# A change to a kernel

A Trainium2 kernel in Tile. Each change is traced through the code before it is run; then its result is given, and at the end why.

## The inputs

From the reference program:

~~~python
kernel_name = 'mk_adaln_d2_jaxref_r8_7e34f6'
~~~

The reference program's inputs, by name, type and shape:

~~~text
L0_attn_x: float32 [8, 256, 128]
L0_attn_W_qkv: float32 [128, 384]
L0_attn_b_qkv: float32 [384]
L0_attn_W_out: float32 [128, 128]
L0_attn_b_out: float32 [128]
L0_ffn_Wfc_s: float32 [128, 512]
L0_ffn_bfc_s: float32 [512]
L0_ffn_Wproj_s: float32 [512, 128]
L0_ffn_bproj_s: float32 [128]
L0_ffn_Wr: float32 [128, 8]
L0_ffn_Wfc: float32 [8, 128, 512]
L0_ffn_bfc: float32 [8, 512]
L0_ffn_Wproj: float32 [8, 512, 128]
L0_ffn_bproj: float32 [8, 128]
L0_c: float32 [8, 128]
L0_wmod: float32 [128, 768]
L1_attn_w_q: float32 [16, 64, 128]
L1_attn_w_k: float32 [16, 64, 128]
L1_attn_w_v: float32 [16, 64, 128]
L1_attn_w_o: float32 [128, 1024]
L1_ffn_gate_w: float32 [128, 16]
L1_ffn_gate_b: float32 [16]
L1_ffn_shared_wg: float32 [128, 64]
L1_ffn_shared_wu: float32 [128, 64]
L1_ffn_shared_wd: float32 [64, 128]
L1_ffn_experts_wg: float32 [16, 128, 64]
L1_ffn_experts_wu: float32 [16, 128, 64]
L1_ffn_experts_wd: float32 [16, 64, 128]
L1_c: float32 [8, 128]
L1_wmod: float32 [128, 768]
~~~

## The kernel

This version passes the check below. Parts that the changes do not touch are left out, as marked.

~~~python
import math
from contextlib import ExitStack
import concourse.bass as bass
import concourse.tile as tile
from concourse import mybir
from concourse.masks import make_causal_mask, make_identity
from concourse._compat import with_exitstack
F32 = mybir.dt.float32
BF16 = mybir.dt.bfloat16
I32 = mybir.dt.int32
AF = mybir.ActivationFunctionType
ALU = mybir.AluOpType
AX = mybir.AxisListType
P = 128
B, S = 8, 256
NT = B * S
TW = 512
# ... lines 18 to 25 left out
MASKED = -1e30
# ... lines 27 to 30 left out
WF, WB, WPK = FC * P, 2 * FC * P, 2 * FC * P + FC
R_MIN, R_MAX = 1e-30, 1e20
@with_exitstack
def general_path(ctx: ExitStack, tc: tile.TileContext, i: dict, out: bass.AP):
    nc = tc.nc
    const = ctx.enter_context(tc.tile_pool(name="const", bufs=1))
# ... lines 37 to 39 left out
    small = ctx.enter_context(tc.tile_pool(name="small", bufs=4))
# ... lines 41 to 69 left out
    w0p = l0.enter_context(tc.tile_pool(name="w0", bufs=1))
# ... lines 71 to 73 left out
    wout = load(w0p, "wout", nc.gpsimd)
    bout = load(w0p, "bout", nc.gpsimd)
    ident = const.tile([P, P], F32, name="ident")
# ... lines 77 to 81 left out
    eps = const.tile([P, 1], F32, name="eps")
# ... lines 83 to 106 left out
    def modulation(n):
        sc = small.tile([P, B], F32, tag="sc", name=f"sc{n}")
# ... lines 109 to 112 left out
        md = const.tile([P, 6, B], F32, tag=f"md{n}", name=f"md{n}")
# ... lines 114 to 126 left out
    md = [modulation(n) for n in range(2)]
    def layernorm(w, m, ks, kc, tag):
# ... lines 129 to 143 left out
        nt_ps = ps_b([P, TW], f"nt{tag}")
# ... lines 145 to 152 left out
    def batch_cols(tiles, b):
        return tiles[b * S // TW][:, bass.ds(b * S % TW, S)]
    def attention(pool, dh, project, scores, finish, layer):
        state = {}
        def stage_scores(b, g, part):
# ... lines 158 to 163 left out
            sc = ps_a([P, nh, nk], f"sc{tag}")
# ... lines 165 to 175 left out
        def stage_transpose(b, g, part):
# ... lines 177 to 181 left out
            pt = pool.tile([P, 4, P], F32, tag="pt", bufs=3, name=f"pt{tag}")
            evacuate(pt, tp)
            state["pt", b, g, part] = pt
        def stage_values(b, g, part):
            pt = state.pop(("pt", b, g, part))
# ... lines 187 to 274 left out
    with tc.tile_pool(name="at0", bufs=2) as ap0:
# ... lines 276 to 304 left out
        def finish0(b, osb):
            tp = ps_b([P, 2, P], f"ot0_{b}")
            for j in range(2):
                nc.tensor.transpose(tp[:, j, :], osb[:, j].rearrange("p n d -> p (n d)"), ident)
            aT = ap0.tile([P, S], F32, tag="aT", name=f"aT0_{b}")
            nc.vector.tensor_scalar(aT, tp.rearrange("p j t -> p (j t)"), bqkv[:, 2:3], None, ALU.add)
            y = ps_d([P, S], f"y0_{b}")
            nc.tensor.matmul(out=y, lhsT=wout, rhs=aT, start=True, stop=True)
            t = ap0.tile([P, S], F32, tag="t", name=f"t0_{b}")
            nc.vector.tensor_scalar(t, y, bout, md[0][:, 2, b : b + 1], ALU.add, ALU.mult)
            xb = batch_cols(x, b)
            nc.vector.tensor_tensor(xb, xb, t, ALU.add)
# ... lines 317 to 321 left out
    with tc.tile_pool(name="ff0", bufs=2) as fp0, tc.tile_pool(name="rt0", bufs=1) as rp0:
# ... lines 323 to 374 left out
    with tc.tile_pool(name="at1", bufs=2) as ap1:
# ... lines 376 to 406 left out
        def scores1(sc, b, head, part):
            nk = sc.shape[2]
            for k in range(sc.shape[1] // 2):
                c = head // 2 + k
                pair = sc[:, 2 * k : 2 * k + 2, :]
# ... lines 412 to 416 left out
        def finish1(b, osb):
            aT = ap1.tile([P, NC1, S], F32, tag="aT", name=f"aT1_{b}")
            for c in range(0, NC1, 2):
                tp = ps_b([P, 2, S], f"ot1_{b}_{c}")
                for k in range(2):
                    for j in range(2):
                        src = osb[:, j, 2 * (c + k) : 2 * (c + k) + 2, :].rearrange("p n d -> p (n d)")
                        nc.tensor.transpose(tp[:, k, bass.ts(j, P)], src, ident)
# ... lines 425 to 428 left out
            xb = batch_cols(x, b)
            nc.vector.scalar_tensor_tensor(xb, y, md[1][:, 2, b : b + 1], xb, ALU.mult, ALU.add)
        attention(ap1, D1, project1, scores1, finish1, 1)
    for w in range(NW):
        layernorm(w, md[1], 3, 4, f"1b{w}")
    with tc.tile_pool(name="ff1", bufs=3) as fp1, tc.tile_pool(name="rt1", bufs=1) as rp1:
        lg = router_logits(w1["gate_w"], E1, "1")
        pr = rp1.tile([P, NTT, E1], F32, name="pr1")
        nc.vector.tensor_tensor(pr, lg, gate_b.unsqueeze(1).to_broadcast([P, NTT, E1]), ALU.add)
        nc.scalar.activation(pr, pr, AF.Sigmoid)
        gates1 = top2_weights(rp1, pr, E1, "1")
        NP = E1 // 2
# ... lines 441 to 455 left out
        def ffn1_project(w, p, a):
# ... lines 457 to 460 left out
            if p == NP:
                t = fp1.tile([P, TW], F32, tag="t", name=f"tf1_{w}")
                nc.vector.tensor_tensor(t, h[w], outs[w], ALU.add)
                for j in range(TW // S):
                    b = w * (TW // S) + j
                    xb = batch_cols(x, b)
                    nc.vector.scalar_tensor_tensor(
                        xb, t[:, bass.ts(j, S)], md[1][:, 5, b : b + 1], xb, ALU.mult, ALU.add
                    )
                ot = ps_b([P, TW // P, P], f"ot_{w}")
                for j in range(TW // P):
                    nc.tensor.transpose(ot[:, j, :], x[w][:, bass.ts(j, P)], ident)
# ... lines 473 to 482 left out
def fast_path(ctx: ExitStack, tc: tile.TileContext, i: dict, out: bass.AP, bad: bass.AP):
    nc = tc.nc
    const = ctx.enter_context(tc.tile_pool(name="const", bufs=1))
# ... lines 486 to 488 left out
    small = ctx.enter_context(tc.tile_pool(name="small", bufs=4))
# ... lines 490 to 493 left out
    w0p = l0.enter_context(tc.tile_pool(name="w0", bufs=1))
    ap0 = l0.enter_context(tc.tile_pool(name="at0", bufs=2))
    pp_scope = ExitStack()
    pp = pp_scope.enter_context(tc.tile_pool(name="ps0", bufs=2, space=bass.MemoryType.PSUM))
# ... lines 498 to 503 left out
    TT = TW // P
# ... lines 505 to 508 left out
    cT = [load(const, "c0", nc.sync)]
# ... lines 510 to 512 left out
    cT.append(load(const, "c1", nc.sync))
# ... lines 514 to 516 left out
    wout = load(w0p, "wout", nc.sync)
    load_x(1)
    wmod.append(load(w0p, "wmod1", nc.sync))
# ... lines 520 to 523 left out
    ident = const.tile([P, P], F32, name="ident")
    make_identity(nc, ident)
    eps = const.tile([P, 1], F32, name="eps")
    nc.vector.memset(eps, EPS)
    minus_half = const.tile([P, 1], F32, name="minus_half")
    nc.vector.memset(minus_half, -0.5)
    nc.vector.memset(good, 1.0)
    allb = const.tile([P, P], BF16, name="allb")
    nc.vector.memset(allb, 1.0)
    hm = const.tile([P, H], F32, name="hm")
    nc.gpsimd.memset(hm, 1.0)
    for base, cm, step in ((0, 1, -D0), (D0 - 1, -1, D0)):
        nc.gpsimd.affine_select(
            out=hm, in_=hm, compare_op=ALU.is_ge, fill=0.0, base=base,
            pattern=[[step, H]], channel_multiplier=cm,
        )
    vm = [ap0.tile([P, 2, H // 2, 64], F32, tag=f"vm{n}", bufs=1, name=f"vm{n}") for n in range(3)]
    def clear_vm(n):
        nc.gpsimd.memset(vm[n], 0.0)
# ... lines 543 to 553 stand in the diff
        nc.gpsimd.iota(ints[:, 64:], pattern=[[0, 1]], base=0, channel_multiplier=1)
        nc.gpsimd.tensor_copy(nums, ints)
        nc.gpsimd.tensor_scalar(rank, num[:, :E1], -1.0, float(E1), ALU.mult, ALU.add)
        nc.gpsimd.memset(before, 1.0)
# ... lines 558 to 563 stand in the diff
            channel_multiplier=0,
        )
    load_x(2)
    load_x(3)
    wr = load(w0p, "wr", nc.sync)
    w1 = {n: load(w1p, n, nc.sync) for n in ("wq1", "wk1", "wv1")}
    wsh = load(w0p, "wsh", nc.sync)
    bp32 = w0p.tile([P, TT, P], F32, name="bp32")
    wds1 = w1p.tile([P, P], F32, name="wds1")
    gate_b = w1p.tile([P, E1], F32, name="gate_b")
    GB, GA, SB, CB, BG, SA, CA = range(7)
    md = [const.tile([P, 7, B], F32, tag=f"md{n}", name=f"md{n}") for n in range(2)]
    silu_c = []
# ... lines 577 to 582 stand in the diff
            nc.tensor.matmul(
                out=mp[:, what, :], lhsT=wmod[n][:, bass.ts(k, P)], rhs=silu_c[n], start=True, stop=True
            )
        m = md[n]
        nc.vector.tensor_copy(m[:, SA:, :], mp[:, SA:, :])
# ... lines 588 to 593 stand in the diff
            neg = small.tile([P, B], F32, tag="neg", name=f"neg{n}{k}")
            sign = small.tile([P, B], F32, tag="sign", name=f"sign{n}{k}")
            g = m[:, k, :]
            nc.vector.tensor_scalar(neg, g, -1.0, None, ALU.mult)
            nc.vector.tensor_scalar(sign, g, 0.0, 2.0, ALU.is_ge, ALU.mult)
# ... lines 599 to 604 stand in the diff
        nc.tensor.transpose(rp, m.rearrange("p k b -> p (k b)"), ident)
        rows = small.tile([7 * B, P], F32, tag="mrows", bufs=2, name=f"mrows{n}")
        nc.vector.tensor_copy(rows, rp)
        rd = dram.tile([7, B, P], F32, name=f"mrd{n}")
        nc.sync.dma_start(out=rd.rearrange("k b p -> (k b) p"), in_=rows)
        return rd
    def spread(t, rd, first, n):
# ... lines 612 to 616 left out
    def layernorm_steps(w, m, ks, kc, tag, ps_, tokens=None):
        measure, normalise, modulate = layernorm_parts(w, m, ks, kc, tag, ps_, tokens)
        def both():
            measure()
            normalise()
        return [both, modulate]
    def layernorm_parts(w, m, ks, kc, tag, ps_, tokens=None, tiles=range(TT)):
# ... lines 624 to 626 left out
        def measure():
            st = small.tile([P, nt, 6], F32, tag="st", name=f"st{tag}")
            mv = small.tile([P, nt, 2], F32, tag="mv", name=f"mv{tag}")
            for k, j in enumerate(tiles):
# ... lines 631 to 633 left out
            rstd = small.tile([P, nt, 1], F32, tag="rstd", name=f"rstd{tag}")
            if by_power:
                nc.vector.tensor_scalar(rstd, mv[:, :, 1:2], EPS, None, ALU.add)
                nc.gpsimd.tensor_tensor(rstd, rstd, minus_half.unsqueeze(1).to_broadcast([P, nt, 1]), ALU.pow)
            kept.extend((mv, rstd))
        def normalise():
            rstd, mv = kept.pop(), kept.pop()
            if not by_power:
                nc.scalar.activation(rstd, mv[:, :, 1:2], AF.Sqrt, bias=eps)
                nc.vector.reciprocal(rstd, rstd)
            xn = lnp.tile([P, nt, P], F32, tag="xn", name=f"xn{tag}")
            for k, j in enumerate(tiles):
                nc.vector.tensor_scalar(
                    xn[:, k, :], x[w][:, j, :], mv[:, k, 0:1], rstd[:, k, :], ALU.subtract, ALU.mult
                )
            kept.append(xn)
        def modulate():
            xn = kept[0]
            nt_ps = ps_([P, nt * P], f"nt{tag}")
            for k in range(nt):
# ... lines 654 to 659 stand in the diff
                )
            if tokens:
                tokens(w, xn)
        return [measure, normalise, modulate]
    def of_batches(rows, w):
        return rows[:, bass.ts(w, 2), :].unsqueeze(2).to_broadcast([P, 2, 2, P])
# ... lines 666 to 670 left out
    def batch_cols(tiles, b):
        return tiles[b * S // TW][:, bass.ds(b * S % TW, S)]
# ... lines 673 to 678 left out
    def causal(pt):
        nc.gpsimd.affine_select(
            out=pt, in_=pt, compare_op=ALU.is_ge, fill=0.0, base=0,
            pattern=[[0, pt.shape[1]], [1, P]], channel_multiplier=-1,
        )
# ... lines 684 to 690 left out
    def top2(*args):
        for step in top2_steps(*args):
            pass
    def top2_steps(pool, p, s12, best, tag, out_of_it=-4.0):
        shape = list(p.shape)
        ne = shape[2]
        rk = rank[:, E1 - ne :].unsqueeze(1).to_broadcast(shape)
# ... lines 698 to 700 left out
        for k in range(2):
            src = p if k == 0 else work
            nc.vector.tensor_reduce(best[:, :, k : k + 1], src, AX.X, ALU.max)
            nc.vector.tensor_tensor(eq, src, best[:, :, k : k + 1].to_broadcast(shape), ALU.is_equal)
            nc.vector.tensor_tensor(eq, eq, rk, ALU.mult)
            nc.vector.tensor_reduce(top, eq, AX.X, ALU.max)
            nc.vector.tensor_tensor(s12[:, :, k, :], rk, top.to_broadcast(shape), ALU.is_equal)
            if k == 0:
                nc.vector.scalar_tensor_tensor(work, s12[:, :, 0, :], out_of_it, p, ALU.mult, ALU.add)
                yield
    class Sorted:
        def __init__(self, pool, tag, ne, nt, nd):
# ... lines 713 to 720 left out
            self.yidx = pool.tile([P, nt, 2], I32, name=f"yidx{tag}")
            self.rowi = pool.tile([P, nd], I32, name=f"rowi{tag}")
            self.widx = pool.tile([P, nd], I32, name=f"widx{tag}")
# ... lines 724 to 732 left out
        def clear(self, zero):
            m = zero.shape[1]
            self.fill = nc.sync.dma_start(
                out=self.xs.rearrange("(p a) c -> p (a c)", p=P).rearrange("p (n m) -> p n m", m=m),
                in_=zero.unsqueeze(1).to_broadcast([P, self.ne * self.cap // m, m]),
            ).ins
            self.scatters = []
        def place(self, *args):
            for _ in self.place_steps(*args):
                pass
        def place_steps(self, first, nt, tokens, ps_):
# ... lines 744 to 755 left out
            yield
            rk = ps_(shape, f"rk{self.tag}_{n}")
            nc.tensor.matmul(out=rk, lhsT=before, rhs=m, start=True, stop=False)
            for k in range(1, nt):
                nc.tensor.matmul(out=rk, lhsT=allb, rhs=mz[:, 3 - k : 3 - k + nt, :], start=False, stop=False)
            nc.tensor.matmul(out=rk, lhsT=allb, rhs=seen.unsqueeze(1).to_broadcast(shape), start=False, stop=True)
            at = self.tmp(shape, "at")
            nc.vector.tensor_tensor(at, rk, self.region.unsqueeze(1).to_broadcast(shape), ALU.add)
            pick = self.tmp([P, nt, 2, ne], "pick")
            nc.vector.tensor_tensor(pick, s, at.unsqueeze(2).to_broadcast([P, nt, 2, ne]), ALU.mult)
            slot = self.slot[:, bass.ds(first, nt)]
            nc.vector.tensor_reduce(slot, pick, AX.X, ALU.add)
            idx = self.tmp([P, nt, 2], "idx", I32)
            nc.vector.tensor_copy(idx, slot)
            for j in range(nt):
                for k in range(2):
                    yield
                    self.apart(nc.gpsimd.indirect_dma_start(
                        out=self.xs[:, :], out_offset=bass.IndirectOffsetOnAxis(ap=idx[:, j, k : k + 1], axis=0),
                        in_=tokens()[:, j, :], in_offset=None,
                    ).ins)
        def apart(self, ins):
            group = f"scatters{self.tag}"
            if len(self.scatters) + 1 < 2 * self.nt:
                if self.scatters:
                    tc.declare_no_dep(ins, group=group, reason="different rows")
                    tc.add_manual_dep(ins, self.fill.name, WAIT, reason="rows are cleared first")
# ... lines 783 to 786 left out
            self.scatters.append(ins)
        def tables(self, *args):
            for _ in self.tables_steps(*args):
                pass
        def tables_steps(self, ps_, rows):
# ... lines 792 to 800 left out
            nc.vector.tensor_tensor(
                more, cnt.unsqueeze(2).to_broadcast([P, ne, nm]), steps.unsqueeze(1).to_broadcast([P, ne, nm]),
# ... lines 803 to 808 left out
            nc.vector.tensor_tensor(
                t8, lower[:, :ne, :ne], nmore.rearrange("p e o -> p o e").to_broadcast([P, ne, ne]), ALU.mult
# ... lines 811 to 814 left out
            nc.vector.scalar_tensor_tensor(
                begin, first_r, float(-P), self.region.unsqueeze(1), ALU.mult, ALU.add
# ... lines 817 to 819 left out
            nc.vector.tensor_tensor(
                on_, tiles.unsqueeze(2).to_broadcast([P, nd, ne]), first_r.to_broadcast([P, nd, ne]), ALU.is_ge
# ... lines 822 to 824 left out
            nc.vector.tensor_tensor(on_, on_, begin.to_broadcast([P, nd, ne]), ALU.mult)
# ... lines 826 to 833 left out
            if rows:
# ... lines 835 to 839 left out
            yield
# ... lines 841 to 845 left out
            nc.vector.tensor_tensor(
                picks, s12, self.region.unsqueeze(1).unsqueeze(1).to_broadcast(shape), ALU.mult
            )
            nc.vector.tensor_reduce(q, picks, AX.X, ALU.add)
            yield
            jump = once([P, 1, ne], "jump")
            nc.vector.tensor_scalar(jump, self.region.unsqueeze(1), -float(P) / cap, None, ALU.mult)
            nc.vector.scalar_tensor_tensor(jump, first_r, float(P), jump, ALU.mult, ALU.add)
            nc.vector.tensor_scalar(jump, jump, float((ne - 1) * P), None, ALU.add)
            nc.vector.tensor_tensor(picks, s12, jump.unsqueeze(1).to_broadcast(shape), ALU.mult)
            jumps = once([P, nt, 2], "jumps")
            nc.vector.tensor_reduce(jumps, picks, AX.X, ALU.add)
            yield
# ... lines 859 to 886 left out
    measure, normalise, modulate = layernorm_parts(0, md[0], SA, CA, "0a0", ps_ln)
    measure()
    modulation(0)
    jm = ap0.tile([P, 4], F32, bufs=1, name="jm")
    nc.vector.tensor_reduce(jm, hm.rearrange("p (g j) -> p j g", j=4), AX.X, ALU.add)
    nc.vector.tensor_scalar(jm, jm, 1.0 / math.sqrt(D0), None, ALU.mult)
    normalise()
# ... lines 894 to 900 stand in the diff
        hb = batch_cols(h, b)
        qk = ps_ln([P, 2, S], f"qk0_{b}")
        for k in range(2):
            nc.tensor.matmul(out=qk[:, k, :], lhsT=wqkv[:, bass.ts(k, P)], rhs=hb, start=True, stop=True)
        qm = ap0.tile([P, 4, S], F32, tag="qm", name=f"qm0_{b}")
        k = ap0.tile([P, S], F32, tag="k", name=f"k0_{b}")
        nc.scalar.activation(k, qk[:, 1, :], AF.Identity, bias=bqkv[:, 1:2])
        for j in range(4):
            nc.scalar.activation(
                qm[:, j, :], qk[:, 0, :], AF.Identity, bias=jb[:, j : j + 1], scale=jm[:, j : j + 1]
            )
        st0["qk", b] = qm, k
    def project_v0(b):
        hb = batch_cols(h, b)
# ... lines 915 to 919 left out
        nc.vector.tensor_tensor(
            vm[b % 3].rearrange("p k a (m c) -> p k (a m) c", m=2)[:, :, :, 0:D0],
            vp.rearrange("p k (h d) -> p k h d", d=D0),
            bv.rearrange("p (h d) -> p h d", d=D0).unsqueeze(1).to_broadcast([P, 2, H, D0]), ALU.add,
        )
    def scores0(b, u, between):
        qm, k = st0["qk", b]
        pt = ap0.tile([P, 4, 512], F32, tag="pt", bufs=4, name=f"pt0_{b}_{u}")
        cols = bass.ts(u // 2, P)
        for half in range(2):
            sc = pp.tile([P, 2, 512], F32, tag="s", name=f"sc0_{b}_{u}_{half}")
            for n in range(2):
                r = bass.ts(2 * half + n, 32)
# ... lines 933 to 946 stand in the diff
        st0["pt", b, u] = pt
    def values0(b, u):
        v = vm[b % 3]
        pt = st0.pop(("pt", b, u))
        if u == 0:
            st0["o", b] = pp.tile([P, 2, S], F32, tag="o", name=f"o0_{b}")
        o = st0["o", b]
        for n in range(2 if u < 2 else 4):
            j = 2 * u + n if u < 2 else n
            for g in range(4):
                q = bass.ds(0, S) if u < 2 else bass.ds(P, P)
                nc.tensor.matmul(
                    out=o[bass.ts(g, 32), j // 2, q], lhsT=v[:, u // 2, 2 * g + j // 2, bass.ds(24 * (j % 2), 32)],
                    rhs=pt[:, g, bass.ts(n, S if u < 2 else P)],
                    start=(u == 0 and n == 0), stop=(u == 2 and n == 3), skip_group_check=True,
                )
    def normalise0(b):
        o = st0.pop(("o", b))
        ot = ap0.tile([P, 2, S // 32, 32], F32, tag="ot", bufs=1, name=f"ot0_{b}")
        nc.vector.transpose(ot.rearrange("p s k c -> p (s k c)"), o.rearrange("p s q -> p (s q)"))
        r = rs0[:, b]
        nc.vector.reciprocal(r, ot[:, :, :, 16:18])
        at = ap0.tile([P, S // 32, 2, 2, D0], F32, tag="t", name=f"at0_{b}")
        for s in range(2):
            nc.vector.tensor_tensor(
                at[:, :, s], ot[:, s, :, 0:16].rearrange("p k (m d) -> p k m d", m=2),
                r[:, s].unsqueeze(3).to_broadcast([P, S // 32, 2, D0]), ALU.mult,
            )
        aT = ap0.tile([P, S], F32, tag="aT", name=f"aT0_{b}")
        nc.vector.transpose(aT, at.rearrange("p k s m d -> p (k s m d)"))
        st0["aT", b] = aT
    def add_bias(w):
        nc.vector.tensor_tensor(by_batch(x[w]), by_batch(x[w]), of_batches(mdb0[:, BG - 1], w), ALU.add)
    def finish0(b):
        aT = st0.pop(("aT", b))
        xb = batch_tokens(b)
        shape = [P, 2, P]
        y = ps_ln(shape, f"y0_{b}")
        for j in range(2):
            nc.tensor.matmul(
                out=y[:, j, :], lhsT=aT[:, bass.ts(j, P)], rhs=mdb0[:, GA - 1, b, :], start=True, stop=True
            )
# ... lines 989 to 995 stand in the diff
    def norm0(bs):
        kept = []
        name = f"0b{bs[0]}"
        def tokens():
            ht = tokens0[bs] = ap0.tile([P, 2 * bs[1], P], F32, tag="ht", bufs=2, name=f"ht{name}")
            nc.gpsimd.tensor_tensor(by_batch(ht), by_batch(kept[0]), rows_of_span(mdb0[:, CB - 1], bs), ALU.mult)
            nc.gpsimd.tensor_tensor(by_batch(ht), by_batch(ht), rows_of_span(mdb0[:, SB - 1], bs), ALU.add)
        first = 2 * (bs[0] % 2)
        return [
            *layernorm_parts(
                bs[0] // 2, md[0], SB, CB, name, ps_ln, lambda w, xn: kept.append(xn),
                range(first, first + 2 * bs[1]),
            ),
            tokens,
        ]
    def route0(bs):
        nt = 2 * bs[1]
        first = 2 * bs[0]
        ts = bass.ds(first, nt)
        name = f"0_{bs[0]}"
        shape = [P, nt, E0]
        lg = ps_ln(shape, f"lg{name}")
        for j in range(nt):
            c = bass.ts((first + j) % TT, P)
            nc.tensor.matmul(out=lg[:, j, :], lhsT=h[bs[0] // 2][:, c], rhs=wr, start=True, stop=True)
        s = z0.s12[:, ts]
        yield from top2_steps(ap0, lg, s, g12[:, ts], name, -1e30)
        yield from z0.place_steps(first, nt, lambda: tokens0[bs], ps_ln)
    def gates0(first, nt):
        ts = bass.ds(first, nt)
        g = g12[:, ts]
        name = f"g0_{first}"
        th = ap0.tile([P, nt, 1], F32, tag="red", name=f"th{name}")
        nc.vector.tensor_tensor(th, g[:, :, 0:1], g[:, :, 1:2], ALU.subtract)
        nc.scalar.activation(th, th, AF.Tanh, scale=0.5)
        yield
        nc.vector.tensor_scalar(g[:, :, 0:1], th, 0.5, 0.5, ALU.mult, ALU.add)
        nc.vector.tensor_scalar(g[:, :, 1:2], th, -0.5, 0.5, ALU.mult, ALU.add)
        pick = ap0.tile([P, nt, 2, E0], F32, tag="pickg", bufs=1, name=f"pick{name}")
        nc.vector.tensor_tensor(pick, z0.s12[:, ts], g.unsqueeze(3).to_broadcast([P, nt, 2, E0]), ALU.mult)
        nc.vector.tensor_tensor(gates[:, ts, 0:E0], pick[:, :, 0, :], pick[:, :, 1, :], ALU.add)
    hid0 = {}
    def shared_hidden0(w):
        for _ in shared_hidden_steps0(w):
            pass
    def shared_hidden_steps0(w):
        hs = hid0[w] = ap0.tile([P, FC, TW], F32, tag="pt", bufs=4, name=f"hs0_{w}")
        for half in range(FC // 2):
            hp = pp.tile([P, 2, TW], F32, tag="s", name=f"hp0_{w}_{half}")
            for k in range(2):
                c = 2 * half + k
                nc.tensor.matmul(out=hp[:, k, :], lhsT=wsh[:, bass.ts(c, P)], rhs=h[w], start=True, stop=True)
            for k in range(2):
                c = 2 * half + k
                nc.scalar.activation(
                    hs[:, c, :], hp[:, k, :], AF.Gelu_apprx_tanh, bias=wsh[:, WB + c : WB + c + 1]
                )
            yield
    def turn_gates0(w):
        gp = ps_ln([P, P], f"gp0_{w}")
        nc.tensor.transpose(gp, gates[:, bass.ts(w, TT), :].rearrange("p j e -> p (j e)"), ident)
        gT = hid0["g", w] = ap0.tile([P, P], F32, tag="gT", bufs=2, name=f"gT0_{w}")
        nc.vector.tensor_copy(gT, gp)
    def shared_project0(w):
        for _ in shared_project_steps0(w):
            pass
    def shared_project_steps0(w):
        hs, gT = hid0.pop(w), hid0.pop(("g", w))
        y = hid0["y", w] = pp.tile([P, TT, P], F32, tag="o", name=f"ysh_{w}")
        for j in range(TT):
# ... lines 1066 to 1071 left out
            yield
    def shared_add0(w):
        t = ap0.tile([P, TT, P], F32, tag="hst", bufs=3, name=f"sh_{w}")
        nc.vector.tensor_tensor(by_batch(t), by_batch(hid0.pop(("y", w))), of_batches(gb0, w), ALU.mult)
        if w == 2:
            yield
# ... lines 1078 to 1081 left out
    def fetch_weights0(n):
        tag, bufs = places[n % 5]
        wt = tl["w", n] = ap0.tile([P, WPK], F32, tag=tag, bufs=bufs, name=f"wt_{n}")
# ... lines 1085 to 1088 left out
    def fetch_rows0(n):
        xg = tl["x", n] = ap0.tile([P, P], F32, tag="xg", bufs=6, name=f"xg_{n}")
# ... lines 1091 to 1096 left out
    def turn0(n):
        xT_ps = ps_ln([P, P], f"xT_{n}")
        nc.tensor.transpose(xT_ps, tl.pop(("x", n)), ident)
        xT = tl["xT", n] = ap0.tile([P, P], F32, tag="xT", bufs=2, name=f"xTs_{n}")
        nc.vector.tensor_copy(xT, xT_ps)
    def hidden0(n):
        xT, wt = tl.pop(("xT", n)), tl["w", n]
        hp = pp.tile([P, FC, P], F32, tag="s", name=f"hp_{n}")
        hs = tl["hs", n] = ap0.tile([P, FC, P], F32, tag="hst", bufs=3, name=f"hst_{n}")
        for c in range(FC):
            nc.tensor.matmul(out=hp[:, c, :], lhsT=wt[:, bass.ts(c, P)], rhs=xT, start=True, stop=True)
        for c in range(FC):
            nc.scalar.activation(hs[:, c, :], hp[:, c, :], AF.Gelu_apprx_tanh, bias=wt[:, WB + c : WB + c + 1])
    def tile_project0(n):
# ... lines 1111 to 1116 left out
        tag, bufs = (("aT", 2), ("k", 2))[n % 2]
        ysb = ap0.tile([P, P], F32, tag=tag, bufs=bufs, name=f"ysb_{n}")
# ... lines 1119 to 1124 left out
    def combine0(pool, b):
# ... lines 1126 to 1131 left out
        nc.vector.tensor_tensor(t, t, gb0[:, b : b + 1, :].to_broadcast([P, 2, P]), ALU.mult)
        xb = batch_tokens(b)
        nc.vector.tensor_tensor(xb, xb, t, ALU.add)
    early, ends, behind = {}, {}, {}
    def at(n, *steps):
        early.setdefault(n, []).extend(steps)
    def at_end(n, *steps):
        ends.setdefault(n, []).extend(steps)
    def at_head(n, head, step):
        behind.setdefault(n, {}).setdefault(head, []).append(step)
    def one(steps):
        return lambda: next(steps, None)
    def apart_on_gpsimd():
        nc.gpsimd.memset(most, P - 0.5)
    def scatter(go, times):
        for _ in range(times):
            apart_on_gpsimd()
# ... lines 1149 to 1188 stand in the diff
    clear_vm(1)
    other_constants()
    zero = ap0.tile([P, 512], F32, tag="hst", bufs=3, name="zero")
    nc.gpsimd.memset(zero, 0.0)
    clear_vm(2)
    z0 = Sorted(xp, "0", E0, NTT, (2 * NT - 2) // P)
    z1 = Sorted(xp, "1", E1, 3 * TT, ND1)
    gates = ap0.tile([P, NTT, 32], F32, bufs=1, name="gates")
    rs0 = ap0.tile([P, B, 2, S // 32, 2], F32, bufs=1, name="rs0")
    wst = []
    def set_up():
        rd0 = rows_of(0, md[0])
        spread(mdb0, rd0, GA, 4)
        spread(gb0.unsqueeze(1), rd0, GB, 1)
# ... lines 1203 to 1209 left out
        for e in range(E0 - 3):
            wst.append(ap0.tile([P, WPK], F32, bufs=1, name=f"wst{e}"))
# ... lines 1212 to 1214 left out
    rd1 = []
    for n in range(N0):
# ... lines 1217 to 1220 left out
        if u == 1 and b + 1 < B:
            project0(b + 1)
            project_v0(b + 1)
        for step in early.pop(n, ()):
            step()
        if n > 1:
# ... lines 1227 to 1242 stand in the diff
        fetch_weights0(n)
    hides[0]()
    finish0(B - 1)
    norm7[0]()
    go6()
    turn_gates0(0)
    hides[0]()
    norm7[1]()
    go6()
# ... lines 1252 to 1262 stand in the diff
    go7()
    scatter(go6, 4)
    hides[1]()
    go7()
    scatter(go7, 4)
    turn_gates0(1)
    hides[1]()
    one(shared_add0(0))()
    for n in range(6):
        fetch_rows0(n)
    tables = one(z0.tables_steps(ps_ln, True))
    for _ in range(4):
# ... lines 1275 to 1283 left out
    one(shared_add0(1))()
    for _ in range(4):
        projects[2]()
    turn0(0)
    last_add = one(shared_add0(2))
# ... lines 1289 to 1305 left out
    for j in range(2):
        gather0(ap0, 0, j)
    shared_hidden0(3)
    shared_project0(3)
    combine0(ap0, 0)
    for step in layernorm_parts(0, md[1], SA, CA, "1a0", ps_ln, tiles=range(2)):
        step()
    one(shared_add0(3))()
# ... lines 1314 to 1316 left out
    lp = l1.enter_context(tc.tile_pool(name="l1", bufs=2))
    dp1 = l1.enter_context(tc.tile_pool(name="rd1", bufs=2, space=bass.MemoryType.DRAM))
    pp = l1.enter_context(tc.tile_pool(name="ps1", bufs=2, space=bass.MemoryType.PSUM))
# ... lines 1320 to 1325 left out
    on = lp.tile([P, 4, 32], F32, bufs=1, name="on")
# ... lines 1327 to 1332 left out
    def project_qk1(b, u):
        hb = batch_cols(h, b)
# ... lines 1335 to 1342 left out
    def project_v1(b, u):
        hb = batch_cols(h, b)
        half, j = divmod(u, 2)
        if j == 0:
            st1["v", b, half] = lp.tile([P, 2, 512], F32, tag="v", bufs=3, name=f"v1_{b}_{half}")
        vp = ps_ln([P, 512], f"vp1_{b}_{u}")
        nc.tensor.matmul(
            out=vp, lhsT=hb[:, bass.ts(j, P)], rhs=w1["wv1"][:, bass.ts(half, 512)], start=True, stop=True
        )
        nc.scalar.copy(st1["v", b, half][:, j, :], vp)
    blocks = ((0, slice(0, S), slice(0, S)), (1, slice(S, 384), slice(P, S)))
    def scores1(b, u, between):
        q, k = st1.pop(("q", b, u)), st1.pop(("k", b, u))
        for m in range(2):
            c = 2 * u + m
            sc = pp.tile([P, 2, 512], F32, tag="s", name=f"sc1_{b}_{c}")
            pt = lp.tile([P, 2, 384], F32, tag="pt", bufs=4, name=f"pt1_{b}_{c}")
            for kb, cols, qs in blocks:
                for n in range(2):
                    r = bass.ts(n, D1)
                    nc.tensor.matmul(
                        out=sc[:, n, cols], lhsT=k[r, m, bass.ts(kb, P)], rhs=q[r, m, qs], start=True, stop=True
                    )
            nc.scalar.activation(pt, sc[:, :, 0:384], AF.Exp, scale=1.0 / math.sqrt(D1))
            for n in range(2):
                w = pt[:, n, :].rearrange("p (a q) -> p a q", q=P)
                causal(w[:, 0:3:2, :])
                for step in between.get(2 * m + n, ()):
                    step()
            st1["pt", b, c] = pt
    def values1(b, u):
        v = st1["v", b, u // 2]
        if u == 0:
            st1["s", b] = pp.tile([P, S], F32, tag="sum", bufs=1, name=f"sum1_{b}")
# ... lines 1377 to 1379 left out
        pts = [st1.pop(("pt", b, 2 * u + m)) for m in range(2)]
# ... lines 1381 to 1440 left out
    def norm1(bs):
        kept = []
        name = f"{bs[0]}_{bs[1]}"
        def tokens():
            ht = tokens1[bs] = lp.tile([P, 2 * bs[1], P], F32, tag="ht", name=f"ht1_{name}")
# ... lines 1446 to 1469 left out
        nc.scalar.activation(p, p, AF.Exp, scale=-1.0)
# ... lines 1471 to 1513 left out
    def weights1(m, t):
        rows = bass.ts(t % 2, I1)
# ... lines 1516 to 1541 left out
    def project_tiles(m):
        a = sq.pop(("a", m))
        y = [pp.tile([P, 2, P], F32, tag=tag, bufs=1, name=f"yq1_{m}_{tag}") for tag in ("o", "sum")]
# ... lines 1545 to 1557 left out
    NP = E1 // 2
# ... lines 1559 to 1562 left out
    def gate_rows(k):
        gT_ps = pp.tile([E1, 2, P], F32, tag="s", name=f"gT1_{k}")
        for j in range(2):
            nc.tensor.transpose(gT_ps[:, j, :], gates1[:, 2 * k + j, :], ident)
# ... lines 1567 to 1571 left out
        for half in range(2):
            if k == 0:
                gp1[half] = lp.tile([P, NP // 2, 2, S], F32, tag="ou", name=f"gp_{half}")
            for n in range(2):
                nc.sync.dma_start(
                    out=gp1[half][bass.ts(n, I1), :, k, :],
                    in_=gate_d[bass.ts(half, NP // 2), n, k, :].partition_broadcast(I1),
# ... lines 1579 to 1584 left out
    def dense_hidden(p):
        gu = pp.tile([P, 2, TW], F32, tag="s", name=f"gud1_{p}")
        for k, what in enumerate(("wg1", "wu1")):
# ... lines 1588 to 1599 left out
    def shared_hidden(w):
        gu = pp.tile([P, 2, TW], F32, tag="s", name=f"gus1_{w}")
        for k, what in enumerate(("wg1", "wu1")):
# ... lines 1603 to 1608 left out
    def shared_project(w):
        a = hid.pop(("s", w))
        for n in range(2):
            tag = {0: "o", 1: "sum", 2: "p", 3: "p"}[w + n]
# ... lines 1613 to 1625 left out
    def gather1(j):
        k, n = divmod(j, 3)
        if n == 0:
            sums["yg", k] = lp.tile([P, 3, 2, P], F32, tag="pt", bufs=4, name=f"yg1_{k}")
        z1.gather(sums["yg", k][:, n], j)
    def combine1(j):
        w, n = divmod(j, TT)
        if n == 0:
            sums[w] = lp.tile([P, TT, P], F32, tag="ht", name=f"tc1_{w}")
        t = sums[w]
        yg, g = sums["yg", j // 3][:, j % 3], g12_1[:, j, :]
        nc.scalar.activation(t[:, n, :], yg[:, 0, :], AF.Copy, scale=g[:, 0:1])
# ... lines 1638 to 1642 left out
    def flag():
        whole = small.tile([P, 1], F32, tag="whole", bufs=1, name="whole")
        nc.vector.tensor_reduce(whole, good, AX.X, ALU.min)
        yield
# ... lines 1647 to 1650 left out
    def first_norm(w):
        return layernorm_parts(w, md[1], SA, CA, f"1a{w}", ps_ln)
    spread(mdb1, rd1[0], GB, 4)
# ... lines 1654 to 1662 left out
    measure, normalise, modulate = layernorm_parts(0, md[1], SA, CA, "1a1", ps_ln, tiles=range(2, TT))
    at_end(0, lambda: combine(1), measure)
    at(1, normalise)
    at_end(1, modulate)
    for j in range(2):
        at_head(0, 1 + 2 * j, lambda j=j: gather(2, j))
        at_head(1, 1 + 2 * j, lambda j=j: gather(3, j))
    at_end(1, lambda: combine(2))
    at_end(2, lambda: combine(3))
    for w in range(1, NW):
        n = 8 * w
        if w > 1:
            for k in range(4):
                at_head(n - 13 + k, 3, lambda w=w, k=k: gather(2 * w + k // 2, k % 2))
            at_end(n - 9, lambda w=w: combine(2 * w))
            at_end(n - 8, lambda w=w: combine(2 * w + 1))
        measure, normalise, modulate = first_norm(w)
        n -= 7 if w > 1 else 6
        at_end(n, measure)
        at(n + 1, normalise)
        at_end(n + 1, modulate)
    for b in range(B - 1):
        n = 4 * b + 6 if b < B - 2 else N - 1
        at(n, *[lambda b=b, u=u: normalise1(b, u) for u in range(4)])
        at_end(n, lambda b=b: finish1(b))
    for bs in ((0, 2), (2, 2), (4, 1), (5, 1)):
        n = 4 * sum(bs) + 2
        measure, normalise, modulate, tokens, add = norm1(bs)
        go = one(route1(bs))
        at_end(n, measure)
        at(n + 1, normalise)
# ... lines 1694 to 1703 stand in the diff
            at_end(n + 7, add)
    tables = one(z1.tables_steps(ps_ln, True))
    at_end(29, tables, lambda: fetch_weights1(4), lambda: fetch_weights1(5))
    at_end(30, *[lambda m=m: fetch_rows1(m) for m in range(4)], *[lambda m=m: find_rows1(m) for m in range(4, NQ)],
          lambda: fetch_weights1(6))
    for n in range(N):
# ... lines 1710 to 1719 left out
        for step in early.pop(n, ()):
# ... lines 1721 to 1730 left out
    go6, go7 = (one(route1((b, 1))) for b in (B - 2, B - 1))
# ... lines 1732 to 1746 left out
    for _ in range(3):
# ... lines 1748 to 1759 left out
    go6()
# ... lines 1761 to 1766 left out
    go6()
# ... lines 1768 to 1773 left out
    go6()
# ... lines 1775 to 1779 left out
    go6()
# ... lines 1781 to 1788 left out
    go7()
    go7()
    shared_project(0)
    shared_project(2)
    go7()
# ... lines 1794 to 1796 left out
    go7()
# ... lines 1798 to 1843 left out
def adaln_two_layers(tc: tile.TileContext, i: dict, out: bass.AP):
    nc = tc.nc
    with tc.tile_pool(name="flag", bufs=1) as fp:
# ... lines 1847 to 1924 left out
~~~

## The check

Each version is built for the chip and then run in the instruction-level simulator with its race detector on. The run must end, and the outputs must be finite and agree with the reference within bounds. A version can fail by a data race, a semaphore race, a deadlock, NaN or inf, wrong values, a read of memory that it has not written, or a refusal by the build. The simulator fills memory that was never written with NaN and refuses most reads of bytes that still belong to an earlier tile. Tile gives a tile its slot at its first write; tiles of one tag take their slots in the order in which the code first writes them, while other ready work may be reordered; a deadlock over slots is found when the kernel is built.

## Change 1, to the kernel above

~~~diff
--- before.py
+++ after.py
@@ -543,11 +543,12 @@
         for m in range(2):
             nc.gpsimd.memset(vm[n].rearrange("p k a c -> p (k a) c")[:, :, 16 + 25 * m : 17 + 25 * m], 1.0)
     clear_vm(0)
-    ints = const.tile([P, 65], I32, name="ints")
+    ints = ap0.tile([P, 65], I32, tag="hst", bufs=3, name="ints")
     nums = const.tile([P, 65], F32, name="nums")
     num, pnum = nums[:, :64], nums[:, 64:]
     rank = const.tile([P, E1], F32, name="rank")
     before = const.tile([P, P], BF16, name="before")
+    masked = const.tile([P, P], BF16, name="masked")
     lower = const.tile([P, E1, E1], F32, name="lower")
     def other_constants():
         nc.gpsimd.iota(ints[:, :64], pattern=[[1, 64]], base=0, channel_multiplier=0)
@@ -558,6 +559,7 @@
         nc.gpsimd.affine_select(
             out=before, in_=before, compare_op=ALU.is_ge, fill=0.0, base=-1, pattern=[[1, P]], channel_multiplier=-1
         )
+        nc.vector.tensor_scalar(masked, ident, MASKED, None, ALU.mult)
         nc.gpsimd.memset(lower, 1.0)
         nc.gpsimd.affine_select(
             out=lower, in_=lower, compare_op=ALU.is_ge, fill=0.0, base=-1, pattern=[[1, E1], [-1, E1]],
@@ -577,6 +579,7 @@
     for n in range(2):
         silu_c.append(small.tile([P, B], F32, tag="sc", name=f"sc{n}"))
         nc.scalar.activation(silu_c[n], cT[n], AF.Silu)
+    nc.scalar.activation(small.tile([P, 1], F32, tag="early", bufs=1, name="early"), eps, AF.Exp)
     def modulation(n):
         mp = ps_ln([P, 7, B], f"mp{n}")
         for k, what in enumerate((SA, CA, GA, SB, CB, GB)):
@@ -588,6 +591,9 @@
         nc.vector.tensor_scalar_add(m[:, CA, :], m[:, CA, :], 1.0)
         nc.vector.tensor_copy(m[:, 0:BG, :], mp[:, 0:BG, :])
     def finish_modulation(n):
+        for _ in finish_modulation_steps(n):
+            pass
+    def finish_modulation_steps(n):
         m = md[n]
         nc.vector.tensor_scalar_add(m[:, CB, :], m[:, CB, :], 1.0)
         for k in (GA, GB):
@@ -599,6 +605,7 @@
             nc.vector.tensor_tensor(neg, neg, g, ALU.max)
             nc.vector.tensor_scalar(neg, neg, 0.25, None, ALU.max)
             nc.vector.scalar_tensor_tensor(g, sign, -1.0, neg, ALU.add, ALU.mult)
+            yield
         nc.vector.tensor_scalar(m[:, BG, :], m[:, GA, :], bout, None, ALU.mult)
     def rows_of(n, m):
         rp = ps_ln([7 * B, P], f"mr{n}")
@@ -654,6 +661,12 @@
                 nc.tensor.transpose(nt_ps[:, bass.ts(k, P)], xn[:, k, :], ident)
             for k in range(nt * P // S):
                 b = w * (TW // S) + tiles[0] * P // S + k
+                if tag.startswith("0a") and w:
+                    nc.scalar.activation(
+                        batch_cols(h, b), nt_ps[:, bass.ts(k, S)], AF.Identity,
+                        bias=m[:, ks, b : b + 1], scale=m[:, kc, b : b + 1],
+                    )
+                    continue
                 nc.vector.tensor_scalar(
                     batch_cols(h, b), nt_ps[:, bass.ts(k, S)], m[:, kc, b : b + 1], m[:, ks, b : b + 1],
                     ALU.mult, ALU.add,
@@ -894,7 +907,7 @@
     modulate()
     jb = ap0.tile([P, 4], F32, bufs=1, name="jb")
     nc.vector.tensor_scalar(jb, jm, bqkv[:, 0:1], None, ALU.mult)
-    SPANS0 = ((0, 2), (2, 2), (4, 2), (6, 1), (7, 1))
+    SPANS0 = ((0, 2), (2, 2), (4, 1), (5, 1), (6, 1), (7, 1))
     most = xp.tile([P, 1], F32, name="most")
     st0 = {}
     def project0(b):
@@ -933,14 +946,15 @@
                 rhs = qm[r, bass.ts(u, 2), :] if u < 2 else qm[r, :, P:]
                 nc.tensor.matmul(
                     out=sc[:, n, :].rearrange("p (a q) -> p a q", q=rhs.shape[2]), lhsT=k[r, cols], rhs=rhs,
-                    start=True, stop=True,
+                    start=True, stop=u < 2,
+                )
+            for n in range(2 if u == 2 else 0):
+                nc.tensor.matmul(
+                    out=sc[:, n, :].rearrange("p (a q) -> p a q", q=P), lhsT=before,
+                    rhs=masked.unsqueeze(1).to_broadcast([P, 4, P]), start=False, stop=True,
                 )
             nc.scalar.activation(pt[:, bass.ts(half, 2), :], sc, AF.Exp)
-            if (b, u) == (B - 1, 2):
-                causal(pt[:, bass.ts(half, 2), :].rearrange("p g (a q) -> p (g a) q", q=P))
-            elif half == 1 and u == 2:
-                causal(pt.rearrange("p g (a q) -> p (g a) q", q=P))
-            elif half == 1:
+            if half == 1 and u < 2:
                 causal(pt.rearrange("p g (a q) -> p (g a) q", q=S)[:, :, 0:P])
             for step in between.get(half, ()):
                 step()
@@ -989,7 +1003,7 @@
         nc.vector.tensor_tensor(xb, xb, y, ALU.add)
     def scale_wout():
         rows = mdb0[:, GA - 1]
-        nc.gpsimd.tensor_tensor(rows, rows, wout.unsqueeze(1).to_broadcast([P, B, P]), ALU.mult)
+        nc.vector.tensor_tensor(rows, rows, wout.unsqueeze(1).to_broadcast([P, B, P]), ALU.mult)
     def rows_of_span(rows, bs):
         return rows[:, bass.ds(*bs), :].unsqueeze(2).to_broadcast([P, bs[1], 2, P])
     tokens0 = {}
@@ -1149,40 +1163,49 @@
             go()
     N0 = 3 * B
     at_end(3, lambda: modulation(1))
-    at_end(4, lambda: finish_modulation(1), lambda: add_bias(0), lambda: scale_wout())
-    at_end(7, lambda: rd1.append(rows_of(1, md[1])))
+    at_end(4, lambda: normalise0(0))
+    at_end(5, lambda: scale_wout(), lambda: add_bias(0), lambda: add_bias(1))
+    ending = one(finish_modulation_steps(1))
+    at_end(7, ending)
+    at_end(9, ending)
+    at_end(10, ending)
+    at_end(13, lambda: rd1.append(rows_of(1, md[1])))
     for w in range(1, NW):
         measure, normalise, modulate = layernorm_parts(w, md[0], SA, CA, f"0a{w}", ps_ln)
         n = 6 * w - 6
         at_end(n, measure)
         at(n + 1, normalise)
+        if w > 1:
+            at_end(n + 1, lambda w=w: add_bias(w))
         at_end(n + 3, modulate)
-        at_end(n + 8, lambda w=w: add_bias(w))
-    for b in range(B - 1):
+    at(6, lambda: finish0(0))
+    for b in range(1, B - 1):
         at_end(3 * b + 4, lambda b=b: normalise0(b))
-        if b < B - 2:
-            at(3 * b + 6, lambda b=b: finish0(b))
-        else:
-            at_end(3 * b + 5, lambda b=b: finish0(b))
+        at_end(3 * b + 5, lambda b=b: finish0(b))
     ways = {}
-    for bs in SPANS0[:3]:
-        n = 3 * sum(bs) + 3
+    spots = {
+        0: ((13, 1), (14, 0), (14, 0), (14, 1), (16, 1), (17, 0), (17, 0), (17, 1)),
+        2: ((19, 1), (20, 0), (20, 0), (20, 0), (20, 1), (21, 0), (21, 1), (21, 1)),
+        4: ((22, 1), (23, 0), (23, 0), (23, 1)), 5: (),
+    }
+    for bs in SPANS0[:4]:
+        n = 3 * sum(bs) + 2
         measure, normalise, modulate, tokens = norm0(bs)
         go = ways[bs] = one(route0(bs))
-        at(n, measure)
-        at_end(n, normalise)
-        at(n + 1, modulate, tokens)
-        at_end(n + 1, go)
-        at(n + 2, go)
-        if bs[0] < 4:
-            at(n + 3, go)
-            for k, unit in enumerate((4, 4, 5, 5, 6, 7, 8, 8)):
-                at_head(n + unit, k % 2, go if k % 2 else lambda go=go: scatter(go, 1))
-        else:
-            at_end(n + 2, go)
+        at_end(n, measure)
+        at(n + 1, normalise)
+        at(n + 2, modulate, tokens)
+        at_end(n + 2, go)
+        at(n + 3, go)
+        if bs[0] < 5:
+            at(n + 4, go)
+        for unit, head in spots[bs[0]]:
+            at_head(unit, head, lambda go=go: scatter(go, 1))
     first_gates, last_gates = one(gates0(0, 8)), one(gates0(8, 8))
-    at_end(20, first_gates)
-    at(22, first_gates)
+    at_end(19, first_gates)
+    at(21, first_gates)
+    norm6, norm7 = norm0(SPANS0[4]), norm0(SPANS0[5])
+    at_end(23, norm6[0])
     project0(0)
     project_v0(0)
     finish_modulation(0)
@@ -1227,16 +1250,15 @@
             values0(*divmod(n - 2, 3))
         for step in ends.pop(n, ()):
             step()
-    go4 = ways[SPANS0[2]]
-    norm6, norm7 = norm0(SPANS0[3]), norm0(SPANS0[4])
-    go6, go7 = one(route0(SPANS0[3])), one(route0(SPANS0[4]))
+    go4, go5 = ways[SPANS0[2]], ways[SPANS0[3]]
+    go6, go7 = one(route0(SPANS0[4])), one(route0(SPANS0[5]))
     hides = [one(shared_hidden_steps0(w)) for w in range(3)]
     projects = [one(shared_project_steps0(w)) for w in range(3)]
-    norm6[0]()
+    norm6[1]()
     values0(B - 1, 1)
+    go5()
+    scatter(go5, 2)
     values0(B - 1, 2)
-    norm6[1]()
-    scatter(go4, 3)
     normalise0(B - 1)
     norm6[2]()
     for n in range(len(wst), E0):
@@ -1252,11 +1274,10 @@
     projects[0]()
     norm7[2]()
     norm6[3]()
-    scatter(go4, 2)
+    scatter(go5, 2)
     projects[0]()
     go7()
     go6()
-    scatter(go4, 3)
     norm7[3]()
     projects[0]()
     projects[0]()
@@ -1694,10 +1715,13 @@
         at_end(n + 1, modulate, tokens)
         at(n + 2, go)
         at_end(n + 2, go, go, go, go)
-        at_end(n + 3, go)
+        if bs[0] < 5:
+            at(n + 4, go)
+        else:
+            at_end(n + 3, go)
         for k in range(4 * bs[1]):
             if bs[0] < 5:
-                at_head(n + 4 + k // 2, 1 + 2 * (k % 2), go)
+                at_head(n + 5 + k // 2, 1 + 2 * (k % 2), go)
             else:
                 at_head(n + 4, k, go)
         if bs[0] < 5:
~~~

### Trace

1. Inventory, in diff order.
 - `ints` moves from `const` to `ap0` tag "hst", bufs 3. `masked` (BF16, 128x128) is new, written in `other_constants`.
 - A throwaway Exp goes into a new `small` tag "early".
 - The body of `finish_modulation` moves into a generator, `finish_modulation_steps`.
 - Layer-0 `modulate` for w>0 moves from Vector to Scalar.
 - `SPANS0` splits (4,2) into (4,1) and (5,1).
 - `scores0`, u==2: causal selection is replaced by a second matmul into each `sc` bank.
 - `scale_wout` moves to Vector.
 - The layer-0 schedule (adds, finishes, norms, routes, scatters) and its tail are rewritten.
 - In layer 1, one `go` and the scatter heads move later for spans below 5.

2. `ints`. `ap0` is opened before this line. The two iotas write columns 0..63 and 64, then `tensor_copy(nums, ints)` reads all 65. `zero` is the next printed "hst" writer, and three slots of 2048 bytes hold 260. No printed line reads `ints` later. In `const`, 260 bytes leave and 256 arrive, so space hardly moves. Closed.

3. "early": `eps` is memset above, and its Exp result is never read. It is a legal SBUF-to-SBUF activation.

4. Does the mask matmul hide the right side? `before` keeps 1 where -1 + j - p >= 0, so before[k,m]=1 for m>k. `masked` is ident times -1e30. The product lhsT.T @ rhs gives out[m,q] = before[q,m] * -1e30, nonzero only for key m > query q. `causal` kept q - m >= 0, the same set. Exp of about -1e30 is 0, as the old fill was. All other products are zeros of finite numbers, so no NaN arises.

5. Shapes and flags for u=2: rhs is `qm[r, :, P:]`, [32,4,128], giving 512 fp32 columns, one bank for each n. The first matmul has start=True, stop=False; the mask has start=False, stop=True over the same 128 partitions and 512 columns. Both mask operands are BF16, and PSUM is fp32. For n=0 and n=1 the open groups lie in different banks, so neither start clears the other's bits; the Trainium skill's PSUM page says the clear covers only the output's own bank.

6. Could the 32-row matmul and the 128-row mask collide in a bank? The measured collision on that page is between different row tiles of one tiling mode. The mask occupies all row groups, overlapping the earlier tile's rows. The Trainium skill's TensorE page says matmuls start and complete in program order. The skill does not give a measurement for this mixed pair, so a small doubt stays. `masked` is written by `other_constants()`, called before the unit loop, and Tile orders Vector's write before the matmul.

7. Scalar `modulate`: Identity with scale `m[:, kc, b]` and bias `m[:, ks, b]` equals the Vector mult then add. Tags "0a1".."0a3" take it; "0b" and "0a0" do not. Both [P,1] operands are in SBUF. The `continue` skips nothing but the Vector call.

8. `finish_modulation_steps(1)`: next 1 does CB and GA, next 2 GB, next 3 the BG tail. It is called at ends 7, 9, 10. `modulation(1)` runs at end 3 and `rows_of(1)` at end 13. For n=0 the loop drains it. Complete.

9. Residual order. Values of batch b finish at unit 3b+4, ahead of that unit's ends. b=0: normalise0 end 4, `scale_wout` end 5, finish0 at 6. b=1: end 7, end 8. b=6: end 22, end 23. Span (0,2) has n=8; its measure is appended to end 8 after finish0(1). `norm6[0]` at end 23 is appended after finish0(6). `add_bias(1)` at end 5 follows 0a1's normalise at 1; w=2 runs at end 7 after early 7, w=3 at end 13 after early 13. All precede their measures.

10. Generator counts for `route0`: one yield in top2, one in place, one before each scatter, so 3+8=11 calls for nt=4 and 3+4=7 for nt=2. (0,2): end 10, early 11, early 12, eight spots. (2,2): 16, 17, 18, eight spots. (4,1): 19, 20, 21, four spots. (5,1): end 22, early 23, tail `go5()`, then 2+2 scatters. The sum with spans 6 and 7 is 32, the 2*NTT that `apart` counts.

11. Slots of "ht", bufs 2. ht(4) is written at 19, and ht(0) ends at 17. ht(5) is written at 22, and ht(2) ends at 21. ht(6) in the tail needs ht(4), ended at 23. ht(7) needs ht(5), whose last `scatter(go5, 2)` precedes `norm7[3]()`. No cycle.

12. Is `idx` safe? idx(4) appears at early 21 while three scatters of (2,2) remain at 21, so two are live. The old tail wrote idx(6) in its third `go6()` before the last `scatter(go4, 3)`, also two live, so the buffer count suffices. "xn": normalise (0,2) at early 9 overlaps 0a2's read at end 9; the old tail held xn7 beside xn6, also two.

13. "red": `th` is written at end 19 and read at 21, possibly beside the top2 tile of (4,1) from end 19 to 20. The printed `th` line gives no bufs, so the pool's 2 apply. Top2's tile tags are left out. Gates (0,8) need spans (0,2) and (2,2), finished selecting at 17.

14. `h`: modulate of batch 4 at 19 follows project0(4) at unit 10. Batch 5 at 22 follows unit 13. 0a2 at end 9 and 0a3 at end 15 precede projects at 10 and 16.

15. Layer 1: (0,2) n=10, go at 14, heads 15..18; (2,2) heads 23..26; (4,1) n=22, go at 26, heads 27,28; (5,1) heads at 30. Call counts are unchanged. "ht" writes at ends 11, 19, 23, 27 meet slots freed at 18 and 26. Now `at_end(n + 7, add)` precedes the scatters at n+8 for two-batch spans; `add`'s body is left out, so whether it touches the tokens cannot be judged.

16. Weighing: scatter counts, slot lifetimes and mask orientation all close. The riskiest new access is the mask matmul accumulating into `sc`; `start=False, stop=True` over identical columns after the in-order first matmul closes it. Residual doubt lies in unseen `add` and mixed row sizes. The forecast is a pass.

Verdict before the run: it passes the check (chance of passing: 77 in 100).

### Result

The version passed the check. It also gave the right result on a Trainium2 chip.

## Why change 1 passed

A near version deadlocked:

~~~text
DeadlockException: Deadlock detected!
Tile ht0b5_1327 (needed by I-1328, InstTensorTensor from kernel.py::1015) is waiting for a slot of tag 'ht' of pool 'at0' (bufs=2); all of that tag's slots are held by ht0b2_1011, ht0b4_1174.
If the tiles on a line above must be live at the same time, raise bufs= for their tag or give some of them another tag.
  line 1947, in kernel: with tile.TileContext(nc) as tc:
~~~

From that version to this one:

~~~diff
--- before.py
+++ after.py
@@ -1186,6 +1186,6 @@
     spots = {
         0: ((13, 1), (14, 0), (14, 0), (14, 1), (16, 1), (17, 0), (17, 0), (17, 1)),
-        2: ((19, 1), (20, 0), (20, 0), (20, 1), (22, 1), (23, 0), (23, 0), (23, 1)),
-        4: ((23, 1),), 5: (),
+        2: ((19, 1), (20, 0), (20, 0), (20, 0), (20, 1), (21, 0), (21, 1), (21, 1)),
+        4: ((22, 1), (23, 0), (23, 0), (23, 1)), 5: (),
     }
     for bs in SPANS0[:4]:
@@ -1258,5 +1258,5 @@
     values0(B - 1, 1)
     go5()
-    scatter(go4, 2)
+    scatter(go5, 2)
     values0(B - 1, 2)
     normalise0(B - 1)
@@ -1275,10 +1275,8 @@
     norm7[2]()
     norm6[3]()
-    scatter(go4, 1)
     scatter(go5, 2)
     projects[0]()
     go7()
     go6()
-    scatter(go5, 2)
     norm7[3]()
     projects[0]()
~~~

The place most likely to break was tag `"ht"` in `ap0`, with `bufs=2`. Spans (0,2), (2,2), (4,1) and (5,1) write their `ht` in units 10, 16, 19 and 22. A slot is free only after the span's last scatter has read `tokens()[:, j, :]`.

The line that keeps it right is the second row of `spots`. It ends at `(21, 0), (21, 1), (21, 1)`, so ht(2) is done before `ht0b5` is first written in unit 22.

The near version ended that row with `(22, 1), (23, 0), (23, 0), (23, 1)`. Three of the eight scatters stood in unit 23, after the tokens step of span (5,1). The message names that state: `ht0b5_1327` waits, and `ht0b2_1011` and `ht0b4_1174` hold both slots. Tile did not run the late scatters first. Likely they stood behind the waiting `InstTensorTensor` on the Pool queue; the message does not say.

ht(4) is live in unit 22 in this version too, so the release of ht(2) decides. The near tail also kept `scatter(go4, 1)` after `norm6[3]()`, with ht(4) and ht(5) both live when ht(6) was wanted. That would likely have been a second block (not run). Here span (4,1) ends in unit 23.

The rule that a tile gets its slot at its first write and a tag's tiles are first written in code order comes from the stated check; likely the order of the Pool queue then kept the late scatters behind that write. The message confirms the blocked slot.

The trace in hindsight. The forecast was right. Step 11 decided it: "ht(5) is written at 22, and ht(2) ends at 21" is the margin that the near version lacked. Step 10's 11 and 7 calls and total of 32 scatters recount correctly.

One detail of step 12 is false. The three scatters of (2,2) in unit 21 are head steps, which run inside `scores0`. The unit loop prints no call of `scores0` from its `early` steps on, so that call stands in the left-out lines before them. The scatters therefore come before idx(4) is written at early 21, and none remain. The slip overstates the need for slots and does no harm. 

Step 12 rested on left-out buffer counts for `idx` and `xn`, step 13 on unseen top2 tags, and step 15 on the body of `add`. The simulator pass settles these for the check. The chip's right result also settles step 6's doubt about a 128-row matmul accumulating after a 32-row one in the same bank, for this kernel.

To carry over. When a schedule splits a span or moves its last readers, list for each tag the unit of every first write and of every tile's last read. With two slots, where the late reads would stand behind the waiting write on one engine's queue, the last read of tile k or of tile k+1 must stand in the code before the first write of tile k+2.
